# A change to a kernel

A Trainium2 kernel in raw Bass. Each change is traced through the code before it is run; then its result is given, and at the end why.

## The inputs

The reference program's inputs, by name, type and shape:

~~~text
x: float32 [3125, 64]
src: int32 [103125]
dst: int32 [103125]
edge_attr_32: float32 [103125, 32]
edge_attr_64: float32 [103125, 64]
edge_type_200: int32 [103125]
edge_weight: float32 [103125]
node_vec: float32 [3125]
L0_gnn_rel_emb: float32 [2, 200, 64]
L0_gnn_w_loop: float32 [2, 64, 64]
L0_gnn_w_fwd: float32 [2, 64, 64]
L0_gnn_w_bwd: float32 [2, 64, 64]
L1_gnn_msg_w1: float32 [2, 96, 64]
L1_gnn_msg_b1: float32 [2, 64]
L1_gnn_msg_w2: float32 [2, 64, 64]
L1_gnn_msg_b2: float32 [2, 64]
L1_gnn_upd_w1: float32 [128, 64]
L1_gnn_upd_b1: float32 [64]
L1_gnn_upd_w2: float32 [64, 64]
L1_gnn_upd_b2: float32 [64]
L2_gnn_init_w: float32 [64, 128]
L2_gnn_init_b: float32 [128]
L2_gnn_te_w1: float32 [128, 128]
L2_gnn_te_b1: float32 [128]
L2_gnn_te_w2: float32 [128, 128]
L2_gnn_te_b2: float32 [128]
L2_gnn_gat_w0: float32 [128, 256]
L2_gnn_att_src0: float32 [8, 32]
L2_gnn_att_dst0: float32 [8, 32]
L2_gnn_gat_b0: float32 [256]
L2_gnn_adj_w0: float32 [128, 256]
L2_gnn_adj_b0: float32 [256]
L2_gnn_bn_g0: float32 [256]
L2_gnn_bn_b0: float32 [256]
L2_gnn_gat_w1: float32 [256, 256]
L2_gnn_att_src1: float32 [8, 32]
L2_gnn_att_dst1: float32 [8, 32]
L2_gnn_gat_b1: float32 [256]
L2_gnn_adj_w1: float32 [256, 256]
L2_gnn_adj_b1: float32 [256]
L2_gnn_bn_g1: float32 [256]
L2_gnn_bn_b1: float32 [256]
L2_gnn_gat_w2: float32 [256, 128]
L2_gnn_att_src2: float32 [8, 16]
L2_gnn_att_dst2: float32 [8, 16]
L2_gnn_gat_b2: float32 [128]
L2_gnn_adj_w2: float32 [256, 128]
L2_gnn_adj_b2: float32 [128]
L2_gnn_bn_g2: float32 [128]
L2_gnn_bn_b2: float32 [128]
L2_gnn_out_w: float32 [128, 64]
L2_gnn_out_b: float32 [64]
L3_gnn_WQ: float32 [64, 64]
L3_gnn_bQ: float32 [64]
L3_gnn_WK: float32 [64, 64]
L3_gnn_bK: float32 [64]
L3_gnn_WE: float32 [64, 64]
L3_gnn_bE: float32 [64]
L3_gnn_WV: float32 [64, 64]
L3_gnn_bV: float32 [64]
~~~

## The kernel

This version passes the check below. Parts that the changes do not touch are left out, as marked.

~~~python
from contextlib import ExitStack
import numpy as np
import concourse.bass as bass
from concourse import mybir
F32 = mybir.dt.float32
I32 = mybir.dt.int32
BF16 = mybir.dt.bfloat16
ALU = mybir.AluOpType
ACT = mybir.ActivationFunctionType
AX = mybir.AxisListType
P = 128
N, E, DIM = 3125, 103125, 64
# ... lines 13 to 16 left out
PAIR = 2
BATCH = PAIR * GROUP
# ... lines 19 to 28 left out
RING, TWO = 4, 2
# ... lines 30 to 35 left out
def build(nc, a, out):
    m = Mem()
    m.norms = 0
    with ExitStack() as ctx:
# ... lines 40 to 46 left out
        m.edge_hots = dram("edge_hots", [P, STEPS, BATCH * P], BF16)
# ... lines 48 to 131 left out
def spread(ap, count):
    return ap.unsqueeze(2).to_broadcast([ap.shape[0], ap.shape[1], count])
def repeat(ap, count):
    return ap.unsqueeze(1).to_broadcast([ap.shape[0], count, ap.shape[1]])
# ... lines 136 to 153 left out
def group_tables(nc, m, a):
    with Stage(nc, "groups") as st:
        loaded, cast, counted, totals = st.sem("dst_loaded"), st.sem("dst_cast"), st.sem("counted"), st.sem("totals")
        step, idx_made, placed, turned = st.sem("step"), st.sem("ids_made"), st.sem("groups_placed"), st.sem("blocks_turned")
# ... lines 158 to 169 left out
        with nc.Block() as block:
# ... lines 171 to 178 left out
            def _(dve):
                n = [0]
                def then(ins):
                    n[0] += 1
                    ins.then_inc(step, 1)
                    dve.wait_ge(step, n[0])
# ... lines 185 to 234 left out
def edge_columns(nc, m, a):
    with Stage(nc, "cols") as st:
        gathered = st.sem("edges_gathered")
        ready, turned, kept, wrote = st.sem("rows_ready"), st.sem("turned"), st.sem("kept"), st.sem("rows_written")
        step = st.sem("step")
# ... lines 240 to 246 left out
        with nc.Block() as block:
# ... lines 248 to 267 left out
            def _(dve):
                n = [0]
                def then(ins):
                    n[0] += 1
                    ins.then_inc(step, 1)
                    dve.wait_ge(step, n[0])
# ... lines 274 to 339 left out
def sort_edges(nc, m, a):
    with Stage(nc, "sort") as st:
# ... lines 342 to 344 left out
        below, degrees, summed, started, starts_out = (st.sem(s) for s in ("below", "degrees", "summed", "starts", "starts_out"))
# ... lines 346 to 354 left out
        diag, same, before = st.sb("diag", [ER, ER]), st.sb("same", [ER, ER]), st.sb("before", [ER, ER])
        base, total, within, new = (st.sb(s, [ER, 1]) for s in ("base", "total", "within", "new"))
# ... lines 357 to 362 left out
        with nc.Block() as block:
            @block.sync
            def _(sp):
                with sp.If(is_unsorted(sp, m) > 0):
# ... lines 367 to 373 left out
                    with sp.Fori(0, EC) as c:
                        sp.wait_ge(delivered, c + 1)
                        sp.dma_start(at32[:, :].unsqueeze(1), attr32[:, ds(c, 1), :]).then_inc(attr_in, 16)
                        sp.dma_start(at64[:, :].unsqueeze(1), attr64[:, ds(c, 1), :]).then_inc(attr_in, 16)
# ... lines 378 to 413 left out
            def _(dve):
                with dve.If(is_unsorted(dve, m) > 0):
# ... lines 416 to 441 left out
                    dve.tensor_tensor_scan(ends[:, :], one_row[:, :], degree[:, :], 0.0, ALU.mult, ALU.add).then_inc(summed, 1)
                    dve.wait_ge(summed, 1)
                    dve.tensor_tensor(ends[:, :], ends[:, :], degree[:, :], ALU.subtract).then_inc(started, 1)
                    dve.wait_ge(ranked, EC)
                    with dve.Fori(0, EC) as c:
                        dve.wait_ge(delivered, c + 1)
                        dve.tensor_copy(index[:, :], edges[:, ds(c, 1), 1]).then_inc(chosen, 1)
                        dve.tensor_copy(value[:, :].unsqueeze(1), edges[:, ds(c, 1), :]).then_inc(chosen, 1)
# ... lines 450 to 460 left out
class Step:
# ... lines 462 to 473 left out
    def total(self, per, plus):
        return self.count(per * self.per_turn, per * self.q + plus)
# ... lines 476 to 479 left out
    def step(self):
        return ds(self.total(1, 0), 1)
def pipeline(eng, *parts, per_turn=RING):
    last = max(lag for lag, _ in parts)
    head = -(-last // per_turn) * per_turn
    whole = STEPS // per_turn * per_turn
    def at(times):
        for t in times:
            for lag, part in parts:
                if 0 <= t - lag < STEPS:
                    part(Step(None, (t - lag) // per_turn, (t - lag) % per_turn, per_turn))
    at(range(head))
    with eng.Fori(head // per_turn, whole // per_turn) as turn:
        for r in range(per_turn):
            for lag, part in parts:
                part(Step(turn, (r - lag) // per_turn, (r - lag) % per_turn, per_turn))
    at(range(whole, STEPS + last))
# ... lines 497 to 509 left out
def blocks_of(nc, eng, m, n, before=0):
    groups = ds(n.total(PAIR, -before), PAIR + before)
    _, ids = nc.values_load_multi_w_load_instructions(m.block_tab[0:1, groups], engines=[eng.engine], min_val=0, max_val=NB - 1)
    return ids
class Gather:
    def __init__(self, nc, m, st, table, width):
        self.m, self.table = m, table
        self.rows = ring_sb(st, "rows", RING, [P, BATCH, width])
        self.index = ring_sb(st, "index", RING, [P, BATCH], I32)
        self.index_in = ring_sem(st, "index_in", RING)
        self.gathered = ring_sem(st, "gathered", RING)
        self.passed = st.sem("passed")
    def load_index(self, sp, used):
        def part(n):
            sp.wait_ge(used, n.total(1, 1))
            sp.dma_start(self.index[n.q][:, :], self.m.src_i[:, n.items()]).then_inc(self.index_in[n.q], 16)
        return part
    def program(self, pool, used):
        def gather(n):
            pool.wait_ge(self.index_in[n.q], n.count(16, 16))
            pool.wait_ge(used, n.total(1, 1))
            pool.sem_inc(self.passed, 1)
            for j in range(BATCH):
                pool.indirect_dma_start(self.rows[n.q][:, j, :], None, self.table,
                                        bass.IndirectOffsetOnAxis(ap=self.index[n.q][:, j:j + 1], axis=0))\
                    .then_inc(self.gathered[n.q], 16)
        pipeline(pool, (0, gather))
    def wait(self, eng, n):
        eng.wait_ge(self.gathered[n.q], n.count(16 * BATCH, 16 * BATCH))
class Hot:
    def __init__(self, m, st, ring):
        self.m, self.ring = m, ring
        self.half = ring_sb(st, "hot_half", TWO, [P, BATCH, P], BF16)
        self.full = ring_sb(st, "hot", ring, [P, BATCH, P])
        self.hot_in = ring_sem(st, "hot_in", TWO)
# ... lines 545 to 555 stand in the diff
        def part(n):
            q = n.of(TWO)
            act.wait_ge(self.hot_in[q], n.seen(TWO, 16, 16))
            act.wait_ge(summed, n.total(per, per))
            act.activation(self.full[n.of(self.ring)][:, :, :], self.half[q][:, :, :], ACT.Copy).then_inc(self.widened, 1)
        return part
    def wait(self, eng, n):
        eng.wait_ge(self.widened, n.total(1, TWO + 1))
def sum_groups(pe, hot, msg, banks, width, summed):
    for g in range(PAIR):
        for j in range(GROUP):
            ins = pe.matmul(place(banks, g, width), hot[:, g * GROUP + j, :], msg[:, g * GROUP + j, 0:width],
                            start=j == 0, stop=j == GROUP - 1)
    ins.then_inc(summed, 1)
def add_groups(nc, dve, m, n, banks, width, added):
    for g, b in enumerate(blocks_of(nc, dve, m, n)):
        dve.wait_ge(added, n.total(PAIR, g + 2 * PAIR))
        dst = m.acc[:, ds(b, 1), 0:width]
        dve.tensor_tensor(dst, dst, place(banks, g, width).unsqueeze(1), ALU.add).then_inc(added, 1)
def wait_added(eng, n, added):
    eng.wait_ge(added, n.total(PAIR, PAIR))
def place(banks, g, width):
    if not isinstance(banks, list):
        return banks[:, g * width:(g + 1) * width]
    return banks[g][:, 0:width]
def compgcn_pass(nc, m, a, layer, table):
    first = layer == 0
    with Stage(nc, f"gcn{layer}") as st:
        g = Gather(nc, m, st, table, DIM)
        rel_loaded, ids_loaded = st.sem("rel_loaded"), st.pair("ids_loaded")
        rel_hot, rel_rows = st.sem("rel_hot"), st.sem("rel_rows")
        comp_made, msg_made = st.sem("comp"), st.sem("msg")
        summed, added = st.sem("summed"), st.sem("added")
        rel = st.sb("rel", [HALF_REL, DIM])
# ... lines 590 to 594 left out
        if first:
# ... lines 596 to 598 left out
            minus_row = st.sb("minus_row", [P, 1])
            half, wide = ring_sb(st, "hot_half", RING, [P, BATCH, P], BF16), ring_sb(st, "hot", TWO, [P, BATCH, P])
            dst, dhot = st.pair_sb("dst", [P, BATCH * P]), st.pair_sb("dhot", [P, BATCH * P], BF16)
        else:
            hot = Hot(m, st, TWO)
            wide = hot.full
        with nc.Block() as block:
            @block.gpsimd
            def _(pool):
                g.program(pool, comp_made)
            @block.sync
            def _(sp):
                def load_ids(n):
                    q = n.of(TWO)
                    sp.wait_ge(rel_hot, n.total(1, 1))
                    sp.dma_start(ids[q][:, :], m.rel_rows[n.group(size=PAIR), :].rearrange("g e -> (g e)")
                                 .partition_broadcast(HALF_REL)).then_inc(ids_loaded[q], 16)
                def load_dst(n):
                    q = n.of(TWO)
                    sp.wait_ge(dst_far, n.total(1, 1))
                    sp.dma_start(dst[q][:, :], m.dst_rows[n.group(size=PAIR), :].rearrange("g e -> (g e)").partition_broadcast(P))\
                      .then_inc(dst_in[q], 16)
                def store_hots(n):
                    q = n.of(TWO)
                    sp.wait_ge(hot_made, n.total(1, 1))
                    sp.dma_start(m.edge_hots[:, n.step(), :], half[n.q][:, :, :].rearrange("p b e -> p (b e)").unsqueeze(1))\
                      .then_inc(hot_out[n.q], 16)
                    sp.wait_ge(dst_hot, n.total(1, 1))
                    sp.dma_start(m.dst_hots[:, n.step(), :], dhot[q][:, :].unsqueeze(1)).then_inc(dhot_out[q], 16)
                sp.dma_start(rel[:, :], a["L0_gnn_rel_emb"][layer, 0:HALF_REL, :]).then_inc(rel_loaded, 16)
                if first:
                    pipeline(sp, (0, g.load_index(sp, comp_made)), (0, load_ids), (0, load_dst), (1, store_hots))
                    for q in range(RING):
                        sp.wait_ge(hot_out[q], 16 * len(range(q, STEPS, RING)))
# ... lines 633 to 639 stand in the diff
                    q = n.of(TWO)
                    act.wait_ge(dst_in[q], n.seen(TWO, 16, 16))
                    wait_past(act, dhot_out[q], n.seen(TWO, 16, 0))
                    act.activation(dhot[q][:, :], dst[q][:, :], ACT.Abs, bias=minus_row[:, 0:1]).then_inc(dst_far, 1)
                    act.wait_ge(dst_far, n.total(1, TWO + 1))
                    act.activation(dhot[q][:, :], dhot[q][:, :], ACT.Relu, scale=-1.0, bias=m.ones[:, 0:1]).then_inc(dst_hot, 1)
                def widen(n):
                    act.wait_ge(hot_made, n.total(1, 1))
                    act.wait_ge(summed, n.total(1, 1))
                    act.activation(wide[n.of(TWO)][:, :, :], half[n.q][:, :, :], ACT.Copy).then_inc(hot_wide, 1)
                if first:
                    act.sem_inc(dst_far, TWO)
                    act.sem_inc(hot_wide, RING)
                    act.wait_ge(negated, 1)
# ... lines 654 to 660 stand in the diff
                    q = n.of(TWO)
                    dve.wait_ge(ids_loaded[q], n.seen(TWO, 16, 16))
                    dve.wait_ge(rel_rows, n.total(1, 1))
                    dve.tensor_scalar(rhot[q][:, :], ids[q][:, :], m.iota_col[0:HALF_REL, 0:1], None, ALU.is_equal)\
                        .then_inc(rel_hot, 1)
                def edge_hot(n):
                    wait_past(dve, hot_out[n.q], n.count(16, 0))
                    dve.wait_ge(hot_wide, n.total(1, 1))
                    dve.tensor_tensor(half[n.q][:, :, :], repeat(iota, BATCH), spread(m.dst_l[:, n.items()], P), ALU.is_equal)\
                        .then_inc(hot_made, 1)
                def messages(n):
                    q = n.of(TWO)
                    dve.wait_ge(rel_rows, n.total(1, TWO + 1))
                    g.wait(dve, n)
                    dve.tensor_tensor(comp[q], g.rows[n.q][:, :, :],
                                      rel_ps[q][:, :].rearrange("p (b d) -> p b d", b=BATCH), ALU.mult)\
                        .then_inc(comp_made, 1)
                    dve.wait_ge(comp_made, n.total(1, RING + 1))
                    dve.wait_ge(summed, n.total(1, 1))
                    for i, w in ((0, m.w_fwd), (1, m.w_bwd)):
                        dve.tensor_tensor(msg[q][:, :, i * DIM:(i + 1) * DIM], comp[q],
                                          spread(w[:, n.items()], DIM), ALU.mult).then_inc(msg_made, 1)
                def adds(n):
                    dve.wait_ge(summed, n.total(1, TWO + 1))
                    add_groups(nc, dve, m, n, sum_ps[n.of(TWO)], 2 * DIM, added)
                dve.memset(m.acc[:, :, :], 0.0).then_inc(added, 1)
                dve.sem_inc(added, 2 * PAIR - 1)
                dve.sem_inc(rel_hot, TWO)
                dve.sem_inc(comp_made, RING)
                if first:
                    dve.tensor_copy(iota, m.iota_row[:, :]).then_inc(iota_put, 1)
                    dve.tensor_single_scalar(minus_row[:, :], m.iota_col[:, :], -1.0, ALU.mult).then_inc(negated, 1)
                    dve.wait_ge(iota_put, 1)
                    pipeline(dve, (0, relation_hot), (0, edge_hot), (1, messages), (3, adds))
                else:
                    pipeline(dve, (0, relation_hot), (1, messages), (3, adds))
            @block.tensor
            def _(pe):
                def relation_rows(n):
                    q = n.of(TWO)
                    pe.wait_ge(rel_hot, n.total(1, TWO + 1))
                    pe.wait_ge(comp_made, n.total(1, RING - 1))
# ... lines 703 to 706 left out
                def sums(n):
# ... lines 708 to 710 left out
                    else:
                        hot.wait(pe, n)
                    pe.wait_ge(msg_made, n.total(2, 2))
                    wait_added(pe, n, added)
                    sum_groups(pe, wide[q], msg[q], sum_ps[q], 2 * DIM, summed)
                pe.sem_inc(rel_rows, TWO)
                pe.sem_inc(summed, TWO)
                pe.wait_ge(rel_loaded, 16)
                pipeline(pe, (0, relation_rows), (2, sums))
def write_table(sp, table, tile, width, stored, ahead, written):
    with sp.Fori(0, NB) as b:
        sp.wait_ge(stored, b + (1 + ahead))
        sp.dma_start(table[ds(b * P, P), :].unsqueeze(1), tile[:, ds(b, 1), 0:width]).then_inc(written, 16)
    sp.wait_ge(written, 16 * NB)
def compgcn_nodes(nc, m, a, layer, x, y):
    with Stage(nc, f"gcn_nodes{layer}") as st:
        loaded, staged, turned = st.sem("loaded"), st.sem("staged"), st.sem("turned")
# ... lines 728 to 732 left out
        with nc.Block() as block:
# ... lines 734 to 741 left out
            def _(dve):
                with dve.Fori(0, NB) as b:
                    dve.wait_ge(turned, b + 1)
                    dve.tensor_copy(flat[:, 0:P].unsqueeze(1), m.acc[:, ds(b, 1), 0:P]).then_inc(staged, 1)
                    dve.tensor_copy(flat[:, P:3 * DIM].unsqueeze(1), x[:, ds(b, 1), :]).then_inc(staged, 1)
# ... lines 747 to 761 left out
            def _(act):
# ... lines 763 to 765 left out
                with act.Fori(0, NB) as b:
# ... lines 767 to 771 left out
                    act.activation(y[:, ds(b, 1), :], res[:, 0:DIM].unsqueeze(1), ACT.Relu).then_inc(stored, 1)
def residual_norm(nc, m, y):
    with Stage(nc, f"norm{m.norms}") as st:
        m.norms += 1
        step, rooted = st.sem("step"), st.sem("rooted")
# ... lines 777 to 779 left out
        with nc.Block() as block:
            @block.vector
            def _(dve):
                n = [0]
                def then(ins):
                    n[0] += 1
                    ins.then_inc(step, 1)
                    dve.wait_ge(step, n[0])
# ... lines 788 to 798 left out
            def _(act):
                act.wait_ge(step, 7)
# ... lines 801 to 806 left out
        loaded, padded, staged, turned = st.sem("loaded"), st.sem("padded"), st.sem("staged"), st.sem("turned")
# ... lines 808 to 867 left out
def load_attr(nc, sp, m, attr, sorted_attr, tile, turned, loaded, *more):
    def load(source):
        def part(n):
            q = n.of(TWO)
            _, firsts = nc.values_load_multi_w_load_instructions(m.first_tab[0:1, n.group(size=PAIR)], engines=[sp.engine],
                                                                 min_val=0, max_val=E - GE)
            sp.wait_ge(turned, n.total(1, 1))
            for g, e in enumerate(firsts):
                sp.dma_start(tile[q][:, g * GROUP:(g + 1) * GROUP, :],
                             source[ds(e, GE), :].rearrange("(j p) d -> p j d", p=P)).then_inc(loaded[q], 16)
        return part
    with sp.If(is_unsorted(sp, m) > 0):
        pipeline(sp, *more, (0, load(sorted_attr)))
    with sp.Else():
        pipeline(sp, *more, (0, load(attr)))
def message_pass(nc, m, a):
    HID, ED = 2 * DIM, 32
    with Stage(nc, "msg") as st:
        g = Gather(nc, m, st, m.pre_table, HID)
        hot = Hot(m, st, TWO)
        w_zeroed, w_loaded, attr_loaded = st.sem("w_zeroed"), st.sem("w_loaded"), st.pair("attr_loaded")
        turned, evacuated, edge_part = st.sem("turned"), st.sem("evacuated"), st.sem("edge_part")
        pre_made, msg_made = st.sem("pre"), st.sem("msg")
        summed, added = st.sem("summed"), st.sem("added")
        w = st.sb("w", [P, GROUP * HID])
        attr = st.pair_sb("attr", [P, BATCH, ED])
        attr_t = st.pair_sb("attr_t", [P, PAIR * P])
        pre = st.pair_sb("pre_s", [P, BATCH, HID])
        msg = st.pair_sb("msg_s", [P, BATCH, HID + 1])
        turn_ps, edge_ps, sum_ps = m.ps[0:2], [m.ps[2:4], m.ps[4:6]], m.ps[6:8]
        with nc.Block() as block:
            @block.gpsimd
            def _(pool):
                g.program(pool, pre_made)
            @block.sync
            def _(sp):
                sp.wait_ge(w_zeroed, 1)
                for l in range(2):
                    for j in range(GROUP):
                        col = j * HID + l * DIM
# ... lines 908 to 914 stand in the diff
                    q = n.of(TWO)
                    act.wait_ge(turned, n.total(1, TWO + 1))
                    act.wait_ge(edge_part, n.total(1, 1))
                    act.activation(attr_t[q][:, :], turn_ps[q][:, 0:PAIR * P], ACT.Copy).then_inc(evacuated, 1)
                def rectify(n):
                    q = n.of(TWO)
                    act.wait_ge(pre_made, n.total(1, RING + 1))
                    act.wait_ge(summed, n.total(1, 1))
# ... lines 923 to 929 stand in the diff
                    q = n.of(TWO)
                    dve.wait_ge(edge_part, n.total(1, TWO + 1))
                    dve.wait_ge(msg_made, n.total(1, 1))
                    g.wait(dve, n)
                    for i in range(PAIR):
                        part = slice(i * GROUP, (i + 1) * GROUP)
                        ins = dve.tensor_tensor(pre[q][:, part, :], g.rows[n.q][:, part, :],
                                                edge_ps[q][i][:, :].rearrange("p (j d) -> p j d", j=GROUP), ALU.add)
                    ins.then_inc(pre_made, 1)
                def adds(n):
                    dve.wait_ge(summed, n.total(1, TWO + 1))
                    add_groups(nc, dve, m, n, sum_ps[n.of(TWO)], HID + 1, added)
                dve.memset(w[:, :], 0.0).then_inc(w_zeroed, 1)
                dve.memset(m.acc[:, :, :], 0.0).then_inc(added, 1)
                dve.sem_inc(added, 2 * PAIR - 1)
                for q in range(TWO):
                    dve.memset(msg[q][:, :, HID:HID + 1], 1.0).then_inc(msg_made, 1)
                dve.sem_inc(pre_made, RING)
                pipeline(dve, (1, preactivations), (3, adds))
            @block.tensor
            def _(pe):
                def turn(n):
                    q = n.of(TWO)
                    pe.wait_ge(attr_loaded[q], n.seen(TWO, 16 * PAIR, 16 * PAIR))
                    pe.wait_ge(evacuated, n.total(1, 1))
                    for i in range(PAIR):
                        ins = pe.transpose(turn_ps[q][:, i * P:(i + 1) * P],
                                           attr[q][:, i * GROUP:(i + 1) * GROUP, :].rearrange("p j d -> p (j d)"), m.ident[:, :])
                    ins.then_inc(turned, 1)
                def edge_products(n):
                    q = n.of(TWO)
                    pe.wait_ge(evacuated, n.total(1, TWO + 1))
                    pe.wait_ge(pre_made, n.total(1, RING - 1))
                    for i in range(PAIR):
                        ins = pe.matmul(edge_ps[q][i][:, :], attr_t[q][:, i * P:(i + 1) * P], w[:, :], start=True, stop=True)
                    ins.then_inc(edge_part, 1)
                def sums(n):
                    q = n.of(TWO)
                    hot.wait(pe, n)
                    pe.wait_ge(msg_made, n.total(1, TWO + 1))
                    wait_added(pe, n, added)
                    sum_groups(pe, hot.full[q], msg[q], sum_ps[q], HID + 1, summed)
                pe.sem_inc(turned, TWO)
                pe.sem_inc(edge_part, TWO)
                pe.sem_inc(summed, TWO)
                pe.wait_ge(w_loaded, 2 * GROUP * 16)
                pipeline(pe, (0, turn), (2, sums), (0, edge_products))
def message_nodes(nc, m, a):
    with Stage(nc, "msg_nodes") as st:
        loaded, biased, rated = st.sem("loaded"), st.sem("biased"), st.sem("rated")
        staged, turned, evac, agged = st.sem("staged"), st.sem("turned"), st.sem("evacuated"), st.sem("agg")
# ... lines 981 to 992 left out
        with nc.Block() as block:
            @block.sync
            def _(sp):
# ... lines 996 to 1000 left out
                sp.dma_start(b_u1[:, :], a["L1_gnn_upd_b1"].unsqueeze(1)).then_inc(loaded, 16)
# ... lines 1002 to 1075 left out
def diffusion_embed(nc, m, a, cur):
    with Stage(nc, "embed") as st:
        loaded, padded, step, sined = st.sem("loaded"), st.sem("padded"), st.sem("step"), st.sem("sined")
        staged, turned, evac = st.sem("staged"), st.sem("turned"), st.sem("evacuated")
# ... lines 1080 to 1087 left out
        with nc.Block() as block:
            @block.sync
            def _(sp):
# ... lines 1091 to 1095 left out
                for tile, name in ((b_in, "init_b"), (b1, "te_b1"), (b2, "te_b2")):
                    sp.dma_start(tile[:, :], a["L2_gnn_" + name].unsqueeze(1)).then_inc(loaded, 16)
            @block.vector
            def _(dve):
                n = [0]
                def then(ins):
                    n[0] += 1
                    ins.then_inc(step, 1)
                    dve.wait_ge(step, n[0])
# ... lines 1105 to 1119 left out
                with dve.Fori(0, NB) as b:
                    dve.wait_ge(product, b + 1)
                    dve.tensor_copy(flat[:, 0:DIM].unsqueeze(1), m.x[:, ds(b, 1), :]).then_inc(staged, 1)
# ... lines 1123 to 1128 left out
            def _(act):
                act.wait_ge(step, 10)
# ... lines 1131 to 1155 left out
def gat_tables(nc, m, a, layer, cur):
    kt, c, wide, full, both = gat_columns(layer)
    width = HEADS * c
    with Stage(nc, f"gat_tab{layer}") as st:
        loaded, folded, staged, padded = st.sem("loaded"), st.sem("folded"), st.sem("staged"), st.sem("padded")
        product, stored, written, step = st.sem("product"), st.sem("stored"), st.sem("written"), st.sem("step")
# ... lines 1162 to 1170 left out
        with nc.Block() as block:
# ... lines 1172 to 1182 left out
            def _(dve):
                n = [0]
                def then(ins):
                    n[0] += 1
                    ins.then_inc(step, 1)
                    dve.wait_ge(step, n[0])
# ... lines 1189 to 1217 left out
            def _(act):
                def keep(b, q):
                    act.wait_ge(product, b + 3)
                    act.activation(m.acc[:, ds(b, 1), 0:both], o_ps[q][:, 0:both].unsqueeze(1), ACT.Copy).then_inc(stored, 1)
                act.sem_inc(stored, 2)
                blocks_by_two(act, keep)
# ... lines 1224 to 1234 left out
def gat_pass(nc, m, layer):
    _, c, wide, full, both = gat_columns(layer)
    ROWS = BATCH * HEADS
    with Stage(nc, f"gat{layer}") as st:
        table = m.xw_table if c == 32 else m.xw_table2
        gather, hots = Gather(nc, m, st, table, full), Hot(m, st, RING)
        rows, hot = gather.rows, hots.full
        took, packed, turn_passed = st.sem("took"), st.sem("packed"), st.sem("turn_passed")
        runs_in, dhot_in = st.pair("runs_in"), st.pair("dhot_in")
        turned, scanned, backed, masked, flagged, picked = (st.sem(s) for s in ("turned", "scanned", "backed", "masked", "flagged", "picked"))
        penal, offered, best, shown, sloped, local = (st.sem(s) for s in ("penal", "offered", "best", "shown", "sloped", "local"))
        raised, fallen, topped, split, parted = (st.sem(s) for s in ("raised", "fallen", "topped", "split", "parted"))
        faded, fade_kept, scaled, added = st.sem("faded"), st.sem("fade_kept"), st.sem("scaled"), st.sem("added")
        dst_rows, joined, logit, leaky, shifted, powered = (st.sem(s) for s in ("dst_rows", "joined", "logit", "leaky", "shifted", "powered"))
        msg_made, summed = st.sem("msg_made"), st.sem("summed")
        msg = ring_sb(st, "msg_s", TWO, [P, BATCH, wide])
        dhot = ring_sb(st, "dhot", TWO, [P, BATCH * P], BF16)
        runs, run_max = ring_sb(st, "runs", TWO, [ROWS, P]), ring_sb(st, "run_max", TWO, [ROWS, P])
        ends = ring_sb(st, "ends_s", TWO, [P, BATCH, HEADS + 1])
        pen, cand = ring_sb(st, "pen", TWO, [P, BATCH]), ring_sb(st, "cand", TWO, [P, BATCH, HEADS])
        al_d, new, rest, fall = (ring_sb(st, s, TWO, [P, PAIR, HEADS]) for s in ("al_d", "new", "rest", "fall"))
        near = ring_sb(st, "near", TWO, [P, PAIR, HEADS])
        fade = ring_sb(st, "fade", TWO, [P, PAIR, HEADS])
        parts = ring_sb(st, "parts", TWO, [P, PAIR, PARTS, 2 * HEADS], BF16)
        al_s = ring_sb(st, "al_s", TWO, [P, BATCH, HEADS])
        drow, lg = ring_sb(st, "drow", TWO, [P, BATCH, 2 * HEADS]), ring_sb(st, "lg", TWO, [P, BATCH, HEADS])
        turn_ps, back_ps, pick_ps, row_ps, sum_ps, e_ps, own_ps = m.ps[0], m.ps[1], m.ps[2], m.ps[3], m.ps[4:6], m.ps[6], m.ps[7]
        kept = [own_ps[:, q * PAIR * HEADS:(q + 1) * PAIR * HEADS].rearrange("p (g h) -> p g h", g=PAIR) for q in range(TWO)]
        powers = e_ps[:, 0:ROWS].rearrange("p (b h) -> p b h", b=BATCH)
        upper = lambda t: t.bitcast(BF16).rearrange("p g (h two) -> p g h two", two=2)[:, :, :, 1]
        with nc.Block() as block:
            @block.gpsimd
            def _(pool):
                gather.program(pool, msg_made)
            @block.sync
            def _(sp):
                def load_runs(n):
                    sp.wait_ge(scanned, n.total(1, 1))
                    sp.dma_start(runs[n.of(TWO)][:, :], m.run_rows[n.group(size=PAIR), :].rearrange("g (j e) -> (g j) e", e=P)
                                 .unsqueeze(1).to_broadcast([BATCH, HEADS, P])).then_inc(runs_in[n.of(TWO)], 16)
                def load_dhot(n):
# ... lines 1276 to 1282 stand in the diff
                    q = n.of(TWO)
                    ids = blocks_of(nc, act, m, n)
                    act.wait_ge(local, n.total(1, 1))
                    act.wait_ge(dst_rows, n.total(1, 1))
                    for g, b in enumerate(ids):
                        act.activation(al_d[q][:, g:g + 1, :], m.al_d[:, ds(b, 1), :], ACT.Copy)
                        ins = act.activation(parts[q][:, g, :, 0:HEADS], m.dst_parts[:, ds(b, 1), :, :]
                                             .rearrange("p o k h -> p (o k) h"), ACT.Copy)
                    ins.then_inc(shown, 1)
                    act.wait_ge(picked, n.total(1, 1))
                    act.activation(ends[q][:, :, HEADS:HEADS + 1], m.run_end[:, n.items()].unsqueeze(2), ACT.Copy).then_inc(flagged, 1)
                def pack(n):
                    gather.wait(act, n)
                    act.wait_ge(logit, n.total(1, 1))
                    act.sem_inc(took, 1)
                    act.activation(al_s[n.of(TWO)][:, :, :], rows[n.q][:, :, wide:full], ACT.Copy).then_inc(packed, 1)
                def fading(n):
                    q = n.of(TWO)
                    act.wait_ge(fallen, n.total(PAIR, PAIR))
                    act.wait_ge(fade_kept, n.total(1, 1))
                    act.activation(fade[q][:, :, :], fall[q][:, :, :], ACT.Exp).then_inc(faded, 1)
                def power(n):
                    q = n.of(TWO)
                    act.wait_ge(shifted, n.total(1, 1))
# ... lines 1307 to 1313 stand in the diff
                def scan(n):
                    q = n.of(TWO)
                    dve.wait_ge(runs_in[q], n.seen(TWO, 16, 16))
                    dve.wait_ge(backed, n.total(1, 1))
                    dve.wait_ge(turned, n.total(1, RING + 1))
                    dve.tensor_tensor_scan(run_max[q][:, :], runs[q][:, :], turn_ps[0:ROWS, 0:P], FAR, ALU.add, ALU.max)\
                        .then_inc(scanned, 1)
                def run_ends(n):
                    q = n.of(TWO)
                    dve.wait_ge(backed, n.total(1, TWO + 1))
                    dve.wait_ge(picked, n.total(1, 1))
                    dve.tensor_tensor(ends[q][:, :, 0:HEADS], back_ps[:, 0:ROWS].rearrange("p (b h) -> p b h", b=BATCH),
                                      spread(m.run_end[:, n.items()], HEADS), ALU.mult).then_inc(masked, 1)
                def maxima(n):
                    q = n.of(TWO)
                    view = pick_ps[:, 0:BATCH * (HEADS + 1)].rearrange("p (b h) -> p b h", b=BATCH)
                    first = n.turn is None and n.total(1, 0) == 0
                    ids = blocks_of(nc, dve, m, n, 0 if first else PAIR)
                    earlier[:], ids = ids[:-PAIR], ids[-PAIR:]
                    dve.wait_ge(picked, n.total(1, TWO + 1))
                    dve.tensor_scalar(pen[q][:, :].unsqueeze(2), view[:, :, HEADS:HEADS + 1], -1.0, -FAR, ALU.add, ALU.mult)\
                        .then_inc(penal, 1)
                    dve.wait_ge(penal, n.total(1, 1))
                    dve.tensor_tensor(cand[q][:, :, :], view[:, :, 0:HEADS], spread(pen[q][:, :], HEADS), ALU.add)\
                        .then_inc(offered, 1)
                    dve.wait_ge(offered, n.total(1, 2))
                    dve.tensor_reduce(near[q][:, :, :], cand[q][:, :, :].rearrange("p (g j) h -> p g h j", g=PAIR), AX.X, ALU.max)\
                        .then_inc(best, 1)
                    dve.wait_ge(best, n.total(1, 1))
                    dve.wait_ge(shown, n.total(1, 1))
                    dve.tensor_tensor(near[q][:, :, :], near[q][:, :, :], al_d[q][:, :, :], ALU.add).then_inc(local, 1)
                    dve.wait_ge(local, n.total(1, TWO + 1))
                    dve.scalar_tensor_tensor(near[q][:, :, :], near[q][:, :, :], 0.2, near[q][:, :, :], ALU.mult, ALU.max)\
                        .then_inc(sloped, 1)
# ... lines 1348 to 1378 left out
                def messages(n):
                    q = n.of(TWO)
                    dve.wait_ge(summed, n.total(PAIR, PAIR * (RING - TWO) + PAIR))
                    dve.wait_ge(powered, n.total(1, 1))
                    dve.tensor_tensor(msg[q][:, :, :].rearrange("p b (h e) -> p b h e", h=HEADS),
                                      rows[n.q][:, :, 0:wide].rearrange("p b (h e) -> p b h e", h=HEADS),
                                      powers.unsqueeze(3).to_broadcast([P, BATCH, HEADS, c + 1]), ALU.mult)\
                        .then_inc(msg_made, 1)
# ... lines 1387 to 1390 left out
                def add(g):
                    def part(n):
# ... lines 1393 to 1400 left out
                        dve.tensor_tensor(by_head, by_head, kept[q][:, g, :].unsqueeze(2).to_broadcast([P, HEADS, c + 1]), ALU.mult)\
                            .then_inc(scaled, 1)
                        dve.wait_ge(summed, n.total(PAIR, PAIR * RING + g + 1))
                        dve.wait_ge(scaled, n.total(PAIR, g + 1))
                        dve.tensor_tensor(dst_acc, dst_acc, sum_ps[g][:, 0:wide].unsqueeze(1), ALU.add).then_inc(added, 1)
# ... lines 1406 to 1412 left out
                dve.sem_inc(msg_made, RING)
# ... lines 1414 to 1416 left out
                pipeline(dve, (2, maxima), (1, scan), (2, logits), (1, run_ends), (2, keep_fade), (3, add(0)), (2, messages),
                         (3, add(1)))
            @block.tensor
            def _(pe):
# ... lines 1421 to 1432 left out
                def pick(n):
                    q = n.of(TWO)
                    hots.wait(pe, n)
# ... lines 1436 to 1438 left out
                    for j in range(BATCH):
                        ins = pe.matmul(pick_ps[:, j * (HEADS + 1):(j + 1) * (HEADS + 1)], hot[n.q][:, j, :], ends[q][:, j, :],
# ... lines 1441 to 1453 left out
                def sums(g):
                    def part(n):
                        q = n.of(TWO)
                        pe.wait_ge(msg_made, n.total(1, RING + 1))
                        pe.wait_ge(added, n.total(PAIR, g + 1))
                        for j in range(GROUP):
                            ins = pe.matmul(sum_ps[g][:, 0:wide], hot[n.q][:, g * GROUP + j, :], msg[q][:, g * GROUP + j, :],
                                            start=j == 0, stop=j == GROUP - 1)
                        ins.then_inc(summed, 1)
# ... lines 1463 to 1467 left out
                pe.sem_inc(summed, PAIR * RING)
                pipeline(pe, (1, turn), (3, sums(0)), (2, dst_gather), (1, turn_back), (3, sums(1)), (1, pick))
def gat_nodes(nc, m, a, layer, cur, nxt):
# ... lines 1471 to 1475 left out
    with Stage(nc, f"gat_nodes{layer}") as st:
        loaded, step, inverted, staged = st.sem("loaded"), st.sem("step"), st.sem("inverted"), st.sem("staged")
# ... lines 1478 to 1486 left out
        with nc.Block() as block:
# ... lines 1488 to 1494 left out
            def _(dve):
                n = [0]
                def then(ins):
                    n[0] += 1
                    ins.then_inc(step, 1)
                    dve.wait_ge(step, n[0])
                dve.wait_ge(loaded, 16 * 5)
                then(dve.tensor_tensor(bias[:, :], bias[:, :], bias2[:, :], ALU.add))
                then(dve.reciprocal(rden[:, :, :].unsqueeze(3), by_head(m.acc[:, :, 0:wide])[:, :, :, c:c + 1]))
# ... lines 1504 to 1515 left out
                then(dve.tensor_scalar(std[:, :].unsqueeze(2), agg[:, :, 1:2], 1e-5, None, ALU.add))
# ... lines 1517 to 1520 left out
                then(dve.tensor_tensor(std[:, :].unsqueeze(2), agg[:, :, 0:1], gain[:, :].unsqueeze(2), ALU.mult))
# ... lines 1522 to 1524 left out
            def _(act):
                def keep(b, q):
# ... lines 1527 to 1531 left out
                act.wait_ge(step, 2)
                blocks_by_two(act, keep)
# ... lines 1534 to 1552 left out
def diffusion_out(nc, m, a, cur):
    with Stage(nc, "gat_out") as st:
# ... lines 1555 to 1557 left out
        with nc.Block() as block:
# ... lines 1559 to 1568 left out
            def _(dve):
                dve.sem_inc(stored, 1)
                dve.wait_ge(loaded, 32)
                with dve.Fori(0, NB) as b:
                    dve.wait_ge(product, b + 2)
                    dve.tensor_tensor(y[:, ds(b, 1), :], o_ps[:, 0:DIM].unsqueeze(1), bias[:, :].unsqueeze(1), ALU.add)\
# ... lines 1575 to 1584 left out
def attention_tables(nc, m, a):
    parts = [(a[f"L3_gnn_W{k}"], a[f"L3_gnn_b{k}"]) for k in "KVQ"]
    with Stage(nc, "att_tab") as st:
        kvq, rest, step = st.sb("kvq", [P, NB, 3 * DIM]), st.sb("rest", [P, NB, DIM]), st.sem("step")
        project_nodes(nc, m, "att_project", parts, kvq, m.pre_table, 2 * DIM)
        with nc.Block() as block:
            @block.vector
            def _(dve):
                dve.tensor_copy(rest[:, :, :], kvq[:, :, 2 * DIM:3 * DIM]).then_inc(step, 1)
                for k in range(PARTS):
                    dve.wait_ge(step, 2 * k + 1)
                    dve.tensor_copy(m.q_parts[:, :, k, :], rest[:, :, :]).then_inc(step, 1)
                    if k < PARTS - 1:
                        dve.wait_ge(step, 2 * k + 2)
                        dve.tensor_tensor(rest[:, :, :], rest[:, :, :], m.q_parts[:, :, k, :], ALU.subtract).then_inc(step, 1)
def attention_pass(nc, m, a):
    d = DIM // HEADS
    scale = float(np.float32(1.0 / np.sqrt(d)))
    TWOS = BATCH // 2
    with Stage(nc, "att") as st:
        g = Gather(nc, m, st, m.pre_table, 2 * DIM)
        hot = Hot(m, st, TWO)
        w_zeroed, w_loaded, attr_loaded = st.sem("w_zeroed"), st.sem("w_loaded"), st.pair("attr_loaded")
        dhot_in, dst_rows = st.pair("dhot_in"), st.sem("dst_rows")
        turned, evacuated, edge_part = st.sem("turned"), st.sem("evacuated"), st.sem("edge_part")
        eb, kq, kqe, score, scaled, clipped, powered = (st.sem(s) for s in ("eb", "kq", "kqe", "score", "scaled", "clipped", "powered"))
        msg_made, summed, added = st.sem("msg"), st.sem("summed"), st.sem("added")
        w = st.sb("w", [P, P])
        bias = st.sb("bias", [P, DIM])
        attr = st.pair_sb("attr", [P, BATCH, DIM])
        attr_t = st.pair_sb("attr_t", [P, TWOS * P])
        dhot = st.pair_sb("dhot", [P, BATCH * P], BF16)
        prod = st.pair_sb("prod", [P, BATCH, DIM])
        sc = st.pair_sb("sc", [P, BATCH * HEADS])
        msg = st.pair_sb("msg_s", [P, BATCH, DIM])
        turn_ps, e_ps, edge_ps, row_ps, sum_ps = m.ps[0], m.ps[1], m.ps[2:4], m.ps[4:6], m.ps[6:8]
        by_item = lambda bank: bank[:, :].rearrange("p (b d) -> p b d", d=DIM)
        powers = e_ps[:, 0:BATCH * HEADS]
        with nc.Block() as block:
            @block.gpsimd
            def _(pool):
                g.program(pool, msg_made)
            @block.sync
            def _(sp):
                def load_dhot(n):
                    q = n.of(TWO)
                    sp.wait_ge(dst_rows, n.total(1, 1))
                    sp.dma_start(dhot[q][:, :].unsqueeze(1), m.dst_hots[:, n.step(), :]).then_inc(dhot_in[q], 16)
                sp.wait_ge(w_zeroed, 1)
                for i in range(2):
                    part = slice(i * DIM, (i + 1) * DIM)
# ... lines 1636 to 1642 stand in the diff
                    q = n.of(TWO)
                    act.wait_ge(turned, n.total(1, TWO + 1))
                    act.wait_ge(edge_part, n.total(1, 1))
                    act.activation(attr_t[q][:, :], turn_ps[:, :], ACT.Copy).then_inc(evacuated, 1)
                def power(n):
                    act.wait_ge(clipped, n.total(1, 1))
                    act.wait_ge(msg_made, n.total(1, RING))
# ... lines 1650 to 1656 stand in the diff
                    q = n.of(TWO)
                    dve.wait_ge(edge_part, n.total(1, TWO + 1))
                    dve.tensor_tensor(by_item(edge_ps[q]), by_item(edge_ps[q]), repeat(bias[:, :], BATCH), ALU.add).then_inc(eb, 1)
                    dve.wait_ge(dst_rows, n.total(1, TWO + 1))
                    g.wait(dve, n)
                    dve.tensor_tensor(prod[q][:, :, :], g.rows[n.q][:, :, 0:DIM], by_item(row_ps[q]), ALU.mult).then_inc(kq, 1)
                    dve.wait_ge(eb, n.total(1, 1))
                    dve.wait_ge(kq, n.total(1, TWO + 1))
                    dve.tensor_tensor(prod[q][:, :, :], prod[q][:, :, :], by_item(edge_ps[q]), ALU.mult).then_inc(kqe, 1)
                    dve.wait_ge(kqe, n.total(1, TWO + 1))
                    dve.tensor_reduce(sc[q][:, :], prod[q][:, :, :].rearrange("p b (h d) -> p (b h) d", d=d), AX.X, ALU.add)\
                        .then_inc(score, 1)
                    dve.wait_ge(score, n.total(1, 1))
                    dve.tensor_scalar(sc[q][:, :], sc[q][:, :], scale, 5.0, ALU.mult, ALU.min).then_inc(scaled, 1)
                    dve.wait_ge(scaled, n.total(1, 1))
                    dve.tensor_single_scalar(sc[q][:, :], sc[q][:, :], -5.0, ALU.max).then_inc(clipped, 1)
                def messages(n):
                    q = n.of(TWO)
                    dve.wait_ge(powered, n.total(1, 1))
                    dve.wait_ge(summed, n.total(1, 1))
                    dve.tensor_tensor(msg[q][:, :, :].rearrange("p b (h d) -> p (b h) d", d=d),
                                      g.rows[n.q][:, :, DIM:2 * DIM].rearrange("p b (h d) -> p b h d", d=d),
                                      spread(powers, d), ALU.mult).then_inc(msg_made, 1)
                def adds(n):
                    dve.wait_ge(summed, n.total(1, TWO + 1))
                    add_groups(nc, dve, m, n, sum_ps[n.of(TWO)], DIM, added)
                dve.memset(w[:, :], 0.0).then_inc(w_zeroed, 1)
                dve.memset(m.acc[:, :, :], 0.0).then_inc(added, 1)
                dve.sem_inc(added, 2 * PAIR - 1)
                dve.sem_inc(msg_made, RING)
                dve.sem_inc(kq, TWO)
                dve.sem_inc(kqe, TWO)
                dve.wait_ge(w_loaded, 48)
                pipeline(dve, (1, scores), (3, adds), (1, messages))
            @block.tensor
            def _(pe):
# ... lines 1693 to 1719 left out
                def sums(n):
                    q = n.of(TWO)
                    hot.wait(pe, n)
                    pe.wait_ge(msg_made, n.total(1, RING + 1))
                    wait_added(pe, n, added)
                    sum_groups(pe, hot.full[q], msg[q], sum_ps[q], DIM, summed)
                for s in (turned, dst_rows, edge_part, summed):
                    pe.sem_inc(s, TWO)
                pe.wait_ge(w_loaded, 48)
                pipeline(pe, (0, turn), (2, sums), (0, edge_products), (0, rows))
# ... lines 1730 to 1737 left out
def kernel(**inputs):
# ... lines 1739 to 1747 left out
    half = P // 2
    freq = np.power(np.float32(1.0 / 10000.0), np.arange(half, dtype=np.float32) / np.float32(half)).astype(np.float32)
    phase = np.repeat(np.array([0.0, np.pi / 2], np.float32), half)
# ... lines 1751 to 1757 left out
~~~

## The check

Each version is built for the chip and then run in the instruction-level simulator with its race detector on. The run must end, and the outputs must be finite and agree with the reference within bounds. A version can fail by a data race, a semaphore race, a deadlock, NaN or inf, wrong values, a read of memory that it has not written, or a refusal by the build. The simulator fills memory that was never written with NaN and refuses most reads of bytes that still belong to an earlier tile. The race detector takes semaphore waits and drains, with what follows from them, as order. Queue order serves between TensorE's matmuls and transposes, except in the row-tile case below; on another engine it does not order a compute instruction's write after an earlier compute instruction's read, whatever the distance. It also counts as data races, when nothing orders them, two engines on one PSUM bank and 32-partition quadrant, reads included; two matmuls from different row tiles of one tiling mode into one bank and quadrant; and two Pool instructions in which different Q7 cores both read or both write the same 16 partitions, the cores being counted from each operand's start partition. A wait on an engine's compute instruction covers its earlier compute instructions. Most reads of SBUF or PSUM bytes last written under another tensor's name are refused, padding included.

## Change 1, to the kernel above

~~~diff
--- before.py
+++ after.py
@@ -545,11 +545,11 @@
         self.widened = st.sem("widened")
     def start(self, act):
         act.sem_inc(self.widened, TWO)
-    def load(self, sp):
+    def load(self, act):
         def part(n):
             q = n.of(TWO)
-            sp.wait_ge(self.widened, n.total(1, 1))
-            sp.dma_start(self.half[q][:, :, :].rearrange("p b e -> p (b e)").unsqueeze(1), self.m.edge_hots[:, n.step(), :])\
+            act.wait_ge(self.widened, n.total(1, 1))
+            act.dma_start(self.half[q][:, :, :].rearrange("p b e -> p (b e)").unsqueeze(1), self.m.edge_hots[:, n.step(), :])\
               .then_inc(self.hot_in[q], 16)
         return part
     def widen(self, act, summed, per):
@@ -633,7 +633,7 @@
                     for q in range(TWO):
                         sp.wait_ge(dhot_out[q], 16 * len(range(q, STEPS, TWO)))
                 else:
-                    pipeline(sp, (0, g.load_index(sp, comp_made)), (0, load_ids), (0, hot.load(sp)))
+                    pipeline(sp, (0, g.load_index(sp, comp_made)), (0, load_ids))
             @block.scalar
             def _(act):
                 def edge_to_dst(n):
@@ -654,7 +654,7 @@
                     pipeline(act, (0, edge_to_dst), (1, widen))
                 else:
                     hot.start(act)
-                    pipeline(act, (1, hot.widen(act, summed, 1)))
+                    pipeline(act, (0, hot.load(act)), (2, hot.widen(act, summed, 1)))
             @block.vector
             def _(dve):
                 def relation_hot(n):
@@ -908,7 +908,7 @@
                         sp.dma_start(w[j * ED:(j + 1) * ED, col:col + DIM], a["L1_gnn_msg_w1"][l, DIM:DIM + ED, :])\
                           .then_inc(w_loaded, 16)
                 load_attr(nc, sp, m, a["edge_attr_32"], m.sorted_attr_32, attr, turned, attr_loaded,
-                          (0, g.load_index(sp, pre_made)), (0, hot.load(sp)))
+                          (0, g.load_index(sp, pre_made)))
             @block.scalar
             def _(act):
                 def keep(n):
@@ -923,7 +923,7 @@
                     act.activation(msg[q][:, :, 0:HID], pre[q][:, :, :], ACT.Relu).then_inc(msg_made, 1)
                 act.sem_inc(evacuated, TWO)
                 hot.start(act)
-                pipeline(act, (0, keep), (1, hot.widen(act, summed, 1)), (1, rectify))
+                pipeline(act, (0, hot.load(act)), (1, keep), (2, hot.widen(act, summed, 1)), (2, rectify))
             @block.vector
             def _(dve):
                 def preactivations(n):
@@ -1276,7 +1276,7 @@
                     q = n.of(TWO)
                     sp.wait_ge(dst_rows, n.total(1, 1))
                     sp.dma_start(dhot[q][:, :].unsqueeze(1), m.dst_hots[:, n.step(), :]).then_inc(dhot_in[q], 16)
-                pipeline(sp, (0, gather.load_index(sp, turned)), (0, hots.load(sp)), (1, load_runs), (1, load_dhot))
+                pipeline(sp, (0, gather.load_index(sp, turned)), (1, load_runs), (1, load_dhot))
             @block.scalar
             def _(act):
                 def bring(n):
@@ -1307,7 +1307,7 @@
                     act.wait_ge(msg_made, n.total(1, RING))
                     act.activation(powers, lg[q][:, :, :], ACT.Exp).then_inc(powered, 1)
                 hots.start(act)
-                pipeline(act, (1, pack), (1, bring), (0, hots.widen(act, summed, PAIR)), (2, fading), (2, power))
+                pipeline(act, (0, hots.load(act)), (2, pack), (2, bring), (1, hots.widen(act, summed, PAIR)), (3, fading), (3, power))
             @block.vector
             def _(dve):
                 earlier = []
@@ -1636,7 +1636,7 @@
                     sp.dma_start(w[part, part], a["L3_gnn_WE"]).then_inc(w_loaded, 16)
                 sp.dma_start(bias[:, :], a["L3_gnn_bE"].partition_broadcast(P)).then_inc(w_loaded, 16)
                 load_attr(nc, sp, m, a["edge_attr_64"], m.sorted_attr_64, attr, turned, attr_loaded,
-                          (0, g.load_index(sp, msg_made)), (0, load_dhot), (0, hot.load(sp)))
+                          (0, g.load_index(sp, msg_made)), (0, load_dhot))
             @block.scalar
             def _(act):
                 def keep(n):
@@ -1650,7 +1650,7 @@
                     act.activation(powers, sc[n.of(TWO)][:, :], ACT.Exp).then_inc(powered, 1)
                 act.sem_inc(evacuated, 1)
                 hot.start(act)
-                pipeline(act, (0, keep), (1, hot.widen(act, summed, 1)), (1, power))
+                pipeline(act, (0, hot.load(act)), (1, keep), (2, hot.widen(act, summed, 1)), (2, power))
             @block.vector
             def _(dve):
                 def scores(n):
~~~

### Trace

1. The hunks in order.
   - 545: `Hot.load` issues its DMA from `act` instead of `sp`. It waits on `widened`, fills `half[q]` (two slots) from `m.edge_hots` and increments `hot_in[q]`.
   - 633: the SP pipeline of `compgcn_pass`, in its `else` branch, loses `hot.load(sp)`.
   - 654: ACT of that branch becomes `(0, hot.load(act)), (2, hot.widen(act, summed, 1))`; the widening was at lag 1.
   - 908: the load leaves SP in `message_pass`.
   - 923: ACT there becomes load at lag 0, `keep` at 1, widen and `rectify` at 2.
   - 1276: the load leaves SP in `gat_pass`.
   - 1307: ACT there becomes load 0, `pack` and `bring` 2, widen 1, `fading` and `power` 3.
   - 1636: the load leaves SP in `attention_pass`.
   - 1650: ACT there becomes load 0, `keep` 1, widen and `power` 2.

2. Hunk 545, legality. A DMA issued from ACT is an HWDGE DMA like one from SP, as the Trainium skill's page on DMA says, and it neither casts nor accumulates: `half` is BF16 and `edge_hots` is BF16. The shapes are the same as before, [P, 1, BATCH*P] on both sides. The increment is 16 on `hot_in[q]`, one semaphore per slot. No refusal comes from this hunk.

3. Hunk 545, who wrote the bytes. `m.edge_hots` is filled in the layer-0 pass by `store_hots`, and SP ends there with `sp.wait_ge(hot_out[q], 16 * len(range(q, STEPS, RING)))` for each slot. The reader is now ACT rather than SP, so is ACT ordered after SP's wait? The layer-1 pass lies in a later `Stage` and a later `nc.Block()`. The Stage code is left out. The other tables written in one stage and read by other engines in the next use the same boundary: `m.acc`, for instance, is filled by DVE in the passes and read in `residual_norm` and `gat_nodes`. No line shown gives a reason to doubt it, and the rest does not rest on it.

4. Semaphore arithmetic, needed for every ACT pipeline. `total(per, plus)` is `count(per * per_turn, per * q + plus)`. With `per = 1` and `per_turn = 4`, turn `k` and remainder `q` give `4k + q + plus`, that is step + plus. As a cross-check, `Hot.wait` uses `n.total(1, TWO + 1)`, which is n + 3: the two given by `start`, plus n + 1 widenings. The two agree.
   - `start` gives `widened` = 2 through `act.sem_inc(self.widened, TWO)`.
   - `load(n)` waits `widened >= n + 1`, so it needs widenings 0 to n - 2 complete.
   - `widen(n)` increments `widened` by 1, and it is the only other increment shown on that semaphore, which belongs to the stage's `Hot`.

5. Hunk 654, the lags by hand. `pipeline` computes `last = 2`, `head = -(-2 // 4) * 4 = 4`, and `at(range(4))` unrolls t = 0..3. Within each t the parts run in the listed order: load at lag 0 first, then widen at lag 2.
   - t = 0: `load(0)` waits `widened >= 1`; the value is 2, so it passes. The widen index is -2 and is skipped.
   - t = 1: `load(1)` waits `>= 2`; the value is 2, so it passes. The widen index is -1 and is skipped.
   - t = 2: `load(2)` waits `>= 3`; the value is 2. `widen(0)`, which would make it 3, is the next part of the same t on the same engine, behind this wait.

   Could another engine raise `widened`? PE only waits on it, through `hot.wait(pe, n)`. SP no longer touches it at all. DVE does not name it. Could ACT pass the wait? The wait is in its own instruction stream, and the page on PSUM calls the ScalarE queue strict FIFO; `widen(0)` is reached only after `load(2)` has gone. So ACT stands at `widened >= 3` for ever.

   Does STEPS reach 2? E is 103125, and a step covers BATCH items of at most P edges. BATCH*DIM columns fill one bank of 512 in `by_item`, which gives BATCH 8, so there are at least 100 steps. `load(2)` is emitted.

6. What the others do in that pass meanwhile. PE at `sums(0)` calls `hot.wait`, which needs `widened >= 3`, and stands too. DVE's `adds(0)` waits `summed >= 3`, PE's increments stay at 2, and DVE stops at it or earlier at a wait on `summed`. SP stops at `comp_made` or `rel_hot`. All of them trace back to ACT. Before the change SP made the wait while ACT widened, so the same count was met by an independent queue.

7. Is there a fault before that point? The layer-0 pass builds no `Hot`, because `hot` is made only in the `else` branch, and its pipelines are untouched. In the layer-1 pass, up to t = 1, ACT issues `load(0)` into `half[0]` and `load(1)` into `half[1]`, two distinct slots with distinct semaphores and nothing read yet. No race arises there.

8. Hunks 908 and 923. `message_pass` has the order load 0, `keep` 1, widen 2, rectify 2. At t = 2 `load(2)` again precedes `widen(0)` and needs 3 against 2. It is the same stop, reached only if the earlier one were absent. `keep` moving to lag 1 adds a further delay but does not feed `widened`.

9. Hunks 1276 and 1307. In `gat_pass` the widening is at lag 1. At t = 2 `load(2)` needs 3. `widen(0)` was issued at t = 1, waiting `hot_in[0] >= 16` and `summed >= n.total(PAIR, PAIR)` = 2; PE gives `summed` 8 at the start. So `load(2)` is met. In general `load(t)` needs widenings up to t - 2, and lag 1 has issued t - 2 by t - 1. This pass closes on its widened count; the shifted `pack` and `bring` lags depend on partly omitted PE lines and are not reached.

10. Hunks 1636 and 1650. `attention_pass` has load 0, `keep` 1, widen 2. `load(2)` needs 3 and finds 2, as in step 5.

11. Weighing. The legality and provenance questions close without a fault. The stop in the layer-1 `compgcn_pass` holds on every schedule, because the waiting instruction and the one that would release it sit in one ACT stream in the wrong order. It is also the first place where the new code runs. The forecast is a hang at ACT's third load.

Verdict before the run: it deadlocks (chance of passing: 2 in 100).

### Result

The version deadlocked.

~~~text
DeadlockException: Deadlock detected!
simulate(): machine quiescent with 7 timeline(s) still parked — deadlock:
  Core 0: ACT waits for an instruction of its own.
  The program has branches, so an instruction said to be still to come may never run.
  Core 0: ACT is stuck at I-2506 (DMACopy, kernel.py:552): gcn1_widened (Sem120) is 2 and must be >= 3. ACT I-2509 (Activation, kernel.py:560) would add 1, but comes 2 instructions after this wait, on the same engine; 9 more instructions would add to it.
  Core 0: PL is stuck at I-2323 (RegisterAlu, just before kernel.py:533): gcn1_index_in_3 (Sem103) is 16 and must be >= 32. SP I-2479 (DMACopy, kernel.py:525) adds 16 on each pass of its loop, and SP is stuck in that loop at I-19073.
  Core 0: DVE is stuck at I-2627 (TensorTensor, kernel.py:681): gcn1_summed (Sem116) is 2 and must be >= 3. PE I-3198 (Matmult, kernel.py:567) would add 1, but comes 8 instructions after I-3190, where PE is stuck; 9 more instructions would add to it.
  Core 0: PE is stuck at I-3190 (EventSemaphore, just before kernel.py:567): gcn1_widened (Sem120) is 2 and must be >= 3. ACT I-2509 (Activation, kernel.py:560) would add 1, but comes 2 instructions after I-2506, where ACT is stuck; 9 more instructions would add to it.
  Core 0: SP is stuck at I-19073 (FusedRegOps, just before kernel.py:614): gcn1_rel_hot (Sem112) is 6 and must be >= 7. DVE I-2680 (TensorScalarPtr, kernel.py:664) would add 1, but comes 15 instructions after I-2627, where DVE is stuck; 5 more instructions would add to it.
~~~

## Trying a fix

Step 5 found it: I-2506 is `load(2)`, reading `gcn1_widened` 2 against 3, with `widen(0)`, I-2509, behind it. Steps 8 and 10 name two more. Each repair must issue `widen(t - 2)` before `load(t)`; reordering the parts supplies that and keeps the change's lags.

~~~diff
--- before.py
+++ after.py
@@ -655,5 +655,5 @@
                 else:
                     hot.start(act)
-                    pipeline(act, (0, hot.load(act)), (2, hot.widen(act, summed, 1)))
+                    pipeline(act, (2, hot.widen(act, summed, 1)), (0, hot.load(act)))
             @block.vector
             def _(dve):
@@ -924,5 +924,5 @@
                 act.sem_inc(evacuated, TWO)
                 hot.start(act)
-                pipeline(act, (0, hot.load(act)), (1, keep), (2, hot.widen(act, summed, 1)), (2, rectify))
+                pipeline(act, (1, keep), (2, hot.widen(act, summed, 1)), (0, hot.load(act)), (2, rectify))
             @block.vector
             def _(dve):
@@ -1651,5 +1651,5 @@
                 act.sem_inc(evacuated, 1)
                 hot.start(act)
-                pipeline(act, (0, hot.load(act)), (1, keep), (2, hot.widen(act, summed, 1)), (2, power))
+                pipeline(act, (1, keep), (2, hot.widen(act, summed, 1)), (0, hot.load(act)), (2, power))
             @block.vector
             def _(dve):
~~~

At t = 2 `widen(0)` now raises `widened` to 3 before `load(2)` asks for it, and the same holds each turn. The wait still protects `half[q]`, and `hot_in[q]` rises again only after its counted wait. The other ACT parts keep their old relative order; `gat_pass` already closes. The remaining risk is an ordering that SP's former wait on `widened` gave to left-out lines, which looks small. Chance of passing: 91 in 100.

The patched version passed the check.

The run confirms that the three passes now end without a race and with values in bounds; the patched version was not run on a chip. It cures the fault and keeps the change's loads on ACT and its lags. No run tested the hunks for `message_pass` and `attention_pass` alone. There `load(t)` now also stands behind the waits of `keep(t - 1)`. `gat_pass` needs no mending.

## Why change 1 failed

A wait can be met only by an increment that does not stand behind it in its own engine's stream. The rule comes from the code and from in-order issue. Before the change SP waited in a stream of its own, while ACT went on to the widening.

A chip would hang too: the Trainium skill's page on PSUM calls the ScalarE queue strict FIFO, and its page on hangs names unsatisfiable waits.

The trace in hindsight. Step 5 decided it, and steps 8 and 10 hold for the other two passes.

Step 3 errs in its example, "read in `residual_norm` and `gat_nodes`": no printed line of `residual_norm` reads `m.acc`, and the printed read in `gat_nodes` is by DVE, the engine that wrote it, so it shows no cross-engine order. That step rested on the left-out `Stage` code, as it said, and the patched version reads `m.edge_hots` from ACT in the same way, which settles the doubt for the checker. Step 9's finding on `gat_pass` is borne out, since the patched version keeps that line. Step 11's claim that this pass comes first rested on left-out call order; the message names `gcn1`.

To carry over. When a ring's load moves onto the engine that also frees the ring's slots, compare the lag between them with the slot count: with two slots and the load listed first, the freeing part may lag by at most one trip, because at a lag of two the third load waits for an instruction behind it. At a lag of two the freeing part has to be listed before the load. With R slots, where each load waits for the freeing of the load R trips earlier, the lag may be at most R - 1 if the load is listed first, and at most R if the freeing part is.
